# A change to a kernel

A Trainium2 kernel in Tile for eight cores. Each change is traced through the code before it is run; then its result is given, and at the end why.

## The inputs

From the reference program:

~~~python
kernel_name = 'mk_recurrent_d1_jaxref_r8_108117'
~~~

The reference program's inputs, by name, type and shape, before any split over the cores:

~~~text
L0_attn_x: bfloat16 [8, 512, 128]
L0_attn_Wq: bfloat16 [128, 128]
L0_attn_bq: bfloat16 [128]
L0_attn_Wdown: bfloat16 [128, 32]
L0_attn_bdown: bfloat16 [32]
L0_attn_Wup: bfloat16 [32, 256]
L0_attn_bup: bfloat16 [256]
L0_attn_Wout: bfloat16 [128, 128]
L0_attn_bout: bfloat16 [128]
L0_ffn_ln1_weight: bfloat16 [128]
L0_ffn_ln1_bias: bfloat16 [128]
L0_ffn_ln2_weight: bfloat16 [128]
L0_ffn_ln2_bias: bfloat16 [128]
L0_ffn_qkv_weight: bfloat16 [192, 128]
L0_ffn_proj_weight: bfloat16 [128, 128]
L0_ffn_router_weight: bfloat16 [128, 8]
L0_ffn_moe_w1: bfloat16 [8, 128, 256]
L0_ffn_moe_w2: bfloat16 [8, 256, 128]
~~~

## The kernel

This version passes the check below.

~~~python
import numpy as np
import ml_dtypes
from concourse import bass, mybir
from concourse import libnrt
BF = mybir.dt.bfloat16
F32 = mybir.dt.float32
HF = mybir.dt.float16
ACT = mybir.ActivationFunctionType
ALU = mybir.AluOpType
AX = mybir.AxisListType
EPS = 1e-05
CAP = 1280.0
NEG = -1.0e30
def input_shard_spec():
    return {"L0_attn_x": (None, ("core_a", "core_b", "hbm"), None)}
def _constants():
    p = np.arange(128)
    ident = np.eye(128, dtype=np.float32)
    same = p[:, None] // 32 == p[None, :] // 32
    strict = (same & (p[:, None] < p[None, :])).astype(np.float32)
    incl = (same & (p[:, None] <= p[None, :])).astype(np.float32)
    ind = np.zeros((128, 2, 8), np.float32)
    for sh in range(2):
        for s4 in range(4):
            ind[s4 * 32 : (s4 + 1) * 32, sh, sh * 4 + s4] = 1.0
    lo = np.zeros((4, 4, 8), np.float32)
    hi = np.zeros((4, 8, 8), np.float32)
    for s in range(4):
        lo[s, s + 1 :, :] = NEG
        hi[s, s + 5 :, :] = NEG
    mask = np.broadcast_to(np.concatenate([lo.reshape(-1), hi.reshape(-1)]), (128, 384))
    packed = np.concatenate([ident, strict, incl, ind.reshape(128, 16), mask], axis=1)
    pre = np.zeros((8, 64, 2, 128), np.float32)
    for c in range(8):
        for c2 in range(8):
            for s2 in range(8):
                for s in range(8):
                    if s2 < s or (s2 == s and c2 < c):
                        pre[c, c2 * 8 + s2, s // 4, (s % 4) * 32 : (s % 4 + 1) * 32] = 1.0
    return packed.astype(ml_dtypes.bfloat16), pre.reshape(8, 64, 256).astype(ml_dtypes.bfloat16)
def _routes(arm):
    rank = arm.logical % 8
    base = arm.logical - rank
    phys = [libnrt.logical_to_physical_core_id(base + r) for r in range(8)]
    masks = {r: libnrt.get_dma_mask_from_physical(phys[r], phys[0]) for r in range(1, 8)}
    return rank, libnrt.PhysicalAddress.from_phys(phys[0]), masks
def kernel(tc, ins, outs):
    nc = tc.nc
    out = outs[0]
    I = {k.replace("L0_", ""): v for k, v in ins.items()}
    packed_np, pre_np = _constants()
    packed_d = nc.inline_tensor(packed_np, name="packed_consts")
    pre_d = nc.inline_tensor(pre_np, name="prefix_masks")
    groups = [list(range(8))]
    isq = float(1.0 / np.sqrt(8.0))
    with (
        tc.sbuf_pool(name="sb", bufs=1) as sb,
        tc.psum_pool(name="psh", bufs=1) as psh,
        tc.psum_pool(name="psa", bufs=3) as psa,
        tc.psum_pool(name="psb", bufs=3) as psb,
    ):
        written_order = tc.manual_schedule(
            engines={mybir.EngineType.PE, mybir.EngineType.Activation, mybir.EngineType.DVE})
        written_order.__enter__()
        def T(shape, dt, name):
            return sb.tile(shape, dt, name=name)
        def A(shape, dt=F32):
            return psa.tile(shape, dt, tag="a", name="a")
        def B(shape, dt=F32):
            return psb.tile(shape, dt, tag="b", name="b")
        x = T([128, 4, 128], BF, "x")
        nc.sync.dma_start(
            out=x[:].rearrange("p (sh c) h -> p sh (c h)", sh=2),
            in_=I["attn_x"][:, :, :].rearrange("(sh s) (bh bl) h -> (s bh) sh (bl h)", sh=2, bl=2))
        cst = T([128, 784], BF, "cst")
        nc.scalar.dma_start(out=cst[:], in_=packed_d[:, :])
        ident = cst[:, 0:128]
        strict = cst[:, 128:256]
        incl = cst[:, 256:384]
        ind = cst[:, 384:400].rearrange("p (i s) -> p i s", i=2)
        mask_lo = cst[:, 400:528]
        mask_hi = cst[:, 528:784]
        wqkv = T([96, 2, 128], BF, "wqkv")
        nc.sync.dma_start(out=wqkv[:], in_=I["ffn_qkv_weight"][:, :].rearrange("(a o) h -> o a h", a=2))
        lnv = T([128, 4], BF, "lnv")
        for k, n in enumerate(["ffn_ln1_weight", "ffn_ln1_bias"]):
            nc.gpsimd.dma_start(out=lnv[:, k : k + 1], in_=I[n][:].unsqueeze(1))
        wdown = T([128, 32], BF, "wdown")
        nc.sync.dma_start(out=wdown[:], in_=I["attn_Wdown"][:, :])
        bdown = T([128, 1], BF, "bdown")
        nc.vector.memset(bdown[:], 1.0)
        nc.gpsimd.dma_start(out=bdown[0:32, :], in_=I["attn_bdown"][:].unsqueeze(1))
        wup = T([128, 256], BF, "wup")
        nc.gpsimd.memset(wup[:], 0.0)
        nc.sync.dma_start(out=wup[0:32, :], in_=I["attn_Wup"][:, :])
        nc.sync.dma_start(out=wup[32:33, :], in_=I["attn_bup"][:].unsqueeze(0))
        wq = T([128, 128], BF, "wq")
        nc.sync.dma_start(out=wq[:], in_=I["attn_Wq"][:, :])
        brow = T([128, 512], BF, "brow")
        nc.gpsimd.memset(brow[:], 0.0)
        nc.sync.dma_start(out=brow[0:1, 0:128], in_=I["attn_bq"][:].unsqueeze(0))
        wproj = T([128, 128], BF, "wproj")
        nc.sync.dma_start(out=wproj[:], in_=I["ffn_proj_weight"][:, :])
        w1 = T([128, 8, 256], BF, "w1")
        nc.sync.dma_start(out=w1[:], in_=I["ffn_moe_w1"][:, :, :].rearrange("e h f -> h e f"))
        w2 = T([128, 8, 2, 128], BF, "w2")
        nc.sync.dma_start(out=w2[:], in_=I["ffn_moe_w2"][:, :, :].rearrange("e (f a) h -> f e a h", a=2))
        wout = T([128, 128], BF, "wout")
        nc.sync.dma_start(out=wout[:], in_=I["attn_Wout"][:, :])
        bout = T([128, 128], BF, "bout")
        nc.sync.dma_start(out=bout[:], in_=I["attn_bout"][:].unsqueeze(0).to_broadcast([128, 128]))
        V, S, P, G = nc.vector, nc.scalar, nc.tensor, nc.gpsimd
        S.preload_act_table_set("natural_log_exp_and_others")
        wdT = T([128, 128], BF, "wdT")
        V.memset(wdT[:], 0.0)
        fill = T([128, 512], BF, "fill")
        V.memset(fill[:], 0.0)
        ones = T([128, 128], BF, "ones")
        V.memset(ones[:], 0.0)
        V.memset(ones[0:1, :], 1.0)
        eps1 = T([128, 2], F32, "eps1")
        V.memset(eps1[:, 0:1], EPS * EPS)
        V.memset(eps1[:, 1:2], EPS)
        idh = T([128, 128], HF, "idh")
        def warm(n, cols=512):
            warm_ps = B([128, cols])
            for _ in range(n):
                P.matmul(warm_ps[:], fill[:, 0:128], fill[:, 0:cols], start=True, stop=True)
        def mm(o, lhsT, rhs, start, stop):
            return P.matmul(o, lhsT, rhs, start=start, stop=stop, skip_group_check=True)
        def stats(src, n, name):
            st = T([128, n, 6], F32, name + "_st")
            mv = T([128, n, 2], F32, name + "_mv")
            for i in range(n):
                V.bn_stats(st[:, i, :], src[:, i, :])
            for i in range(n):
                V.bn_aggr(mv[:, i, :], st[:, i, :])
            return mv
        lnf = T([128, 4], F32, "lnf")
        xn = T([128, 4, 128], HF, "xn")
        xm = T([128, 4, 128], HF, "xm")
        lnT = T([128, 512], HF, "lnT")
        qk2 = T([128, 8, 128], HF, "qk2")
        v2 = T([128, 8, 8, 8], HF, "v2")
        xnT = T([128, 512], BF, "xnT")
        lv = T([128, 2, 4], F32, "lv")
        rs = T([128, 2, 4], F32, "rs")
        mvs = [stats(x[:, 2 * sh : 2 * sh + 2, :], 2, f"ln1{sh}") for sh in range(2)]
        warm(7)
        V.tensor_copy(lnf[:, 0:2], lnv[:, 0:2])
        tpd = B([32, 128], BF)
        P.transpose(tpd[:], wdown[:], ident)
        def root(v, sh, exp):
            t = slice(2 * sh, 2 * sh + 2)
            if exp:
                S.activation(rs[:, v, t], lv[:, v, t], ACT.Exp, scale=-0.5)
            elif v:
                S.activation(lv[:, 1, t], mvs[sh][:, :, 1], ACT.Ln, bias=eps1[:, 1:2])
            else:
                S.activation(lv[:, 0, t], mvs[sh][:, :, 1], ACT.Ln, bias=eps1[:, 0:1], scale=1.0 + EPS)
        root(0, 0, False)
        S.copy(idh[:], ident)
        root(0, 0, True)
        root(0, 1, False)
        root(1, 0, False)
        root(0, 1, True)
        root(1, 1, False)
        S.copy(wdT[0:32, :], tpd[:])
        S.activation(rs[:, 1, :], lv[:, 1, :], ACT.Exp, scale=-0.5)
        def normalise(eng, dst, v, i):
            eng.tensor_scalar(dst[:, i, :], x[:, i, :], mvs[i // 2][:, i % 2, 0:1], rs[:, v, i : i + 1],
                              op0=ALU.subtract, op1=ALU.mult)
        wt = T([128, 2, 192], BF, "wt")
        wtp = [A([128, 96], BF) for hh in range(2)]
        tv = [wtp[hh][:].rearrange("p (g c) -> p g c", g=2) for hh in range(2)]
        for hh in range(2):
            P.transpose(wtp[hh][:], wqkv[:, hh, :], ident[0:96, 0:96])
        lnT_ps = [A([128, 256], HF), B([128, 256], HF)]
        for i in range(4):
            normalise(V, xm, 0, i)
            P.transpose(lnT_ps[i // 2][:].rearrange("h (s bl bh) -> h bl s bh", s=4, bl=2)[:, i % 2], xm[:, i, :], idh[:])
        for hh in range(2):
            S.copy(wt[:, hh, 0:64].rearrange("p (g c) -> p g c", g=2), tv[hh][:, :, 0:32])
            S.copy(wt[:, hh, 64:128].rearrange("p (g q d) -> p g q d", g=2, q=4),
                   tv[hh][:, :, 32:40].unsqueeze(2).to_broadcast([128, 2, 4, 8]))
        for sh in range(2):
            S.activation(lnT[:, sh * 256 : (sh + 1) * 256], lnT_ps[sh][:], ACT.Identity,
                         bias=lnf[:, 1:2], scale=lnf[:, 0:1])
        pw = B([128, 2, 256])
        mm(pw[:, 0], wdT[:], wup[:], True, True)
        mm(pw[:, 1], bdown[:].to_broadcast([128, 128]), wup[:], True, True)
        for i in range(4):
            normalise(V, xn, 1, i)
        wpn = T([128, 2, 128], BF, "wpn")
        for j in range(2):
            G.tensor_copy(wpn[:, :, j * 64 : (j + 1) * 64].rearrange("p a (d c) -> p a d c", d=8),
                          wproj[:].rearrange("p (a c d) -> p a d c", a=2, c=8))
        wp = T([128, 2, 2, 128], BF, "wp")
        G.memset(wp[:], 0.0)
        for k, n in enumerate(["ffn_ln2_weight", "ffn_ln2_bias"]):
            nc.gpsimd.dma_start(out=lnv[:, k + 2 : k + 3], in_=I[n][:].unsqueeze(1))
        wr = T([128, 8], BF, "wr")
        nc.gpsimd.dma_start(out=wr[:], in_=I["ffn_router_weight"][:, :])
        pre = T([64, 2, 128], BF, "pre")
        pid = nc.gpsimd.partition_id()
        nc.gpsimd.dma_start(
            out=pre[:], in_=pre_d[bass.ds(pid, 1), :, :].rearrange("a k (i t) -> (a k) i t", i=2))
        G.tensor_copy(lnf[:, 2:4], lnv[:, 2:4])
        iota8 = T([128, 4, 2, 8], F32, "iota8")
        G.iota(iota8[:], pattern=[[0, 8], [1, 8]], base=0, channel_multiplier=0, allow_small_or_imprecise_dtypes=True)
        def qk_heads(sh):
            pq = A([128, 4, 128])
            for s in range(4):
                for hh in range(2):
                    mm(pq[hh * 64 : (hh + 1) * 64, s, :], lnT[:, (sh * 4 + s) * 64 : (sh * 4 + s + 1) * 64],
                       wt[:, hh, 0:128], True, True)
            return pq
        def qk_evac(sh, pq):
            S.copy(qk2[:, sh * 4 : sh * 4 + 4, :], pq[:])
        wkv = T([128, 256], BF, "wkv")
        def kv_weights(lo):
            for c, p, dst in ((0, 128, wkv[:, 0:256]), (1, 1, brow[0:1, 256:512])):
                pwv = pw[0:p, c].rearrange("p (g c) -> p g c", c=16)
                if lo:
                    S.copy(dst[:, 0:128].rearrange("p (g d) -> p g d", d=8), pwv[:, :, 0:8])
                else:
                    S.copy(dst[:, 128:256].rearrange("p (d g) -> p d g", d=8),
                           pwv[:, :, 8:16].rearrange("p g d -> p d g"))
        for hh in range(2):
            V.tensor_copy(wt[:, hh, 128:192].rearrange("p (d g q) -> p d g q", d=8, g=2),
                          tv[hh][:, :, 40:48].rearrange("p g d -> p d g").unsqueeze(3).to_broadcast([128, 8, 2, 4]))
        pq0 = qk_heads(0)
        qk_evac(0, pq0)
        tp = B([128, 512], HF)
        for i in range(4):
            P.transpose(tp[:, i * 128 : (i + 1) * 128], xn[:, i, :], idh[:])
        V.tensor_copy(xnT[:], tp[:])
        pq1 = qk_heads(1)
        kv_weights(True)
        qk_evac(1, pq1)
        def v_heads():
            pq = A([128, 8, 64])
            for s in range(8):
                for hh in range(2):
                    mm(pq[hh * 64 : (hh + 1) * 64, s, :], lnT[:, s * 64 : (s + 1) * 64], wt[:, hh, 128:192], True, True)
            return pq
        st = {}
        def products(sh):
            nt, mask = ((4, mask_lo), (8, mask_hi))[sh]
            pr = T([128, 4, nt, 64], HF, f"pr2_{sh}")
            V.tensor_tensor(
                pr[:], qk2[:, sh * 4 : sh * 4 + 4, 0:64].unsqueeze(2).to_broadcast([128, 4, nt, 64]),
                qk2[:, 0:nt, 64:128].unsqueeze(1).to_broadcast([128, 4, nt, 64]), op=ALU.mult)
            st[sh] = (nt, mask, pr)
        def pair_scores(sh, d0=0, d1=8):
            nt, mask, pr = st[sh][:3]
            if d0 == 0:
                sc = A([128, 4, nt, 8])
                st[sh] += (sc,)
                mm(sc[:].rearrange("p s t h -> p (s t h)"), ident, mask, True, False)
            sc = st[sh][3]
            scf = sc[:].rearrange("p s t h -> p (s t h)")
            for d in range(d0, d1):
                mm(scf, idh[:], pr[:].rearrange("p s t (h d) -> p (s t h) d", d=8)[:, :, d], False, d == 7)
            if d1 == 8:
                st[sh] = (nt, sc)
        def softmax(sh):
            nt, sc = st[sh]
            nm = T([128, 4, 8], BF, f"nm2_{sh}")
            V.tensor_reduce(nm[:], sc[:].rearrange("p s t h -> p s h t"), axis=AX.X, op=ALU.max, negate=True)
            mm(sc[:], ident, nm[:].unsqueeze(2).to_broadcast([128, 4, nt, 8]), False, True)
            e2 = T([128, 4, nt, 8], HF, f"e2_{sh}")
            S.activation(e2[:].rearrange("p s t h -> p (s t h)"), sc[:].rearrange("p s t h -> p (s t h)"),
                         ACT.Exp, scale=isq)
            st[sh] = (nt, e2)
        def denominator(sh):
            nt, e2 = st[sh]
            ao = A([128, 5, 64])
            zp = ao[:, 4, 0:32].rearrange("p (s h) -> p s h", h=8)
            for t in range(nt):
                mm(zp, idh[:], e2[:, :, t, :], t == 0, t == nt - 1)
            rz = T([128, 4, 8], F32, f"rz2_{sh}")
            S.activation(rz[:], zp, ACT.Ln)
            S.activation(rz[:], rz[:], ACT.Exp, scale=-1.0)
            st[sh] = (nt, e2, ao, rz)
        def values(sh, t0, t1):
            nt, e2, ao, rz = st[sh]
            for t in range(t0, t1):
                s0 = max(t - 4 * sh, 0)
                pv = T([128, 4 - s0, 8, 8], HF, f"pv{sh}_{t}")
                V.tensor_tensor(
                    pv[:], e2[:, s0:4, t, :].unsqueeze(2).to_broadcast([128, 4 - s0, 8, 8]),
                    v2[:, t].unsqueeze(1).to_broadcast([128, 4 - s0, 8, 8]), op=ALU.mult)
                mm(ao[:, s0:4, :], idh[:], pv[:].rearrange("p s d h -> p s (d h)"), t == 0, t == nt - 1)
        h1 = [psh.tile([128, 2, 128], F32, name=f"h1_{k}") for k in range(2)]
        xl = T([128, 4, 128], HF, "xl")
        l2T = T([128, 512], HF, "l2T")
        def project(sh):
            nt, e2, ao, rz = st[sh]
            aos = T([128, 4, 64], HF, f"aos{sh}")
            V.tensor_tensor(
                aos[:].rearrange("p s (d h) -> p s d h", d=8), ao[:, 0:4, :].rearrange("p s (d h) -> p s d h", d=8),
                rz[:].unsqueeze(2).to_broadcast([128, 4, 8, 8]), op=ALU.mult)
            aoT = T([128, 2, 128], HF, f"aoT{sh}")
            tp = A([128, 2, 128], HF)
            for m in range(2):
                P.transpose(tp[:, m, :], aos[:, 2 * m : 2 * m + 2, :].rearrange("p s c -> p (s c)"), idh[:])
            S.copy(aoT[:], tp[:])
            st[sh] = aoT
        def project_out(sh):
            aoT = st[sh]
            for s4 in range(4):
                for bl in range(2):
                    for hh in range(2):
                        c0 = hh * 64 + bl * 32
                        mm(h1[sh][s4 * 32 : (s4 + 1) * 32, bl, :], aoT[:, s4 // 2, c0 : c0 + 32],
                           wp[:, hh, s4 % 2, :], False, hh == 1)
        def ln2_stats(sh):
            mv2 = stats(h1[sh], 2, f"ln2{sh}")
            rb = T([128, 2], F32, f"rb{sh}")
            S.activation(rb[:], mv2[:, :, 1], ACT.Ln, bias=eps1[:, 1:2])
            S.activation(rb[:], rb[:], ACT.Exp, scale=-0.5)
            st[sh] = (mv2, rb)
        nmr = T([128, 2], F32, "nmr")
        def ln2_apply(sh):
            mv2, rb = st[sh]
            if sh == 0:
                V.scalar_tensor_tensor(nmr[:], mv2[:, :, 0], -1.0, rb[:], op0=ALU.mult, op1=ALU.mult)
            for i in range(2):
                if sh == 0:
                    S.activation(xl[:, i, :], h1[0][:, i, :], ACT.Identity, bias=nmr[:, i : i + 1], scale=rb[:, i : i + 1])
                else:
                    V.tensor_scalar(xl[:, 2 + i, :], h1[1][:, i, :], mv2[:, i, 0:1], rb[:, i : i + 1],
                                    op0=ALU.subtract, op1=ALU.mult)
        def ln2_transpose(sh):
            tp = A([128, 256], HF)
            for i in range(2):
                P.transpose(tp[:, i * 128 : (i + 1) * 128], xl[:, 2 * sh + i, :], idh[:])
            S.activation(l2T[:, sh * 256 : (sh + 1) * 256], tp[:], ACT.Identity, bias=lnf[:, 3:4], scale=lnf[:, 2:3])
        def logits(sh):
            lg = A([128, 2, 8])
            for i in range(2):
                mm(lg[:, i, :], l2T[:, (2 * sh + i) * 128 : (2 * sh + i + 1) * 128], wr[:], True, True)
            st[sh] = lg
        mx = T([128, 4, 8], F32, "mx")
        mi = T([128, 4, 8], mybir.dt.uint32, "mi")
        pick = T([128, 4, 2, 8], F32, "pick")
        sel = T([128, 2, 2, 8], BF, "sel")
        self_ = sel[:].rearrange("p a b e -> p (a b) e")
        def route(sh):
            lg = st[sh]
            for i in range(2):
                V.max(mx[:, 2 * sh + i, :], lg[:, i, :])
            for i in range(2):
                V.max_index(mi[:, 2 * sh + i, :], mx[:, 2 * sh + i, :], lg[:, i, :])
        def select():
            V.tensor_tensor(pick[:], iota8[:], mi[:, :, 0:2].unsqueeze(3).to_broadcast([128, 4, 2, 8]), op=ALU.is_equal)
            V.tensor_tensor(self_, pick[:, :, 0], pick[:, :, 1], op=ALU.add)
        q1 = T([128, 4, 128], BF, "q1")
        k1 = T([128, 4, 128], BF, "k1")
        v1 = T([128, 4, 128], BF, "v1")
        e1 = T([128, 4, 16, 9, 16], BF, "e1")
        rz1 = T([128, 4, 16], F32, "rz1")
        nm1 = T([128, 4, 16], BF, "nm1")
        pr1 = [T([128, 2048], BF, f"pr1_{i}") for i in range(4)]
        every = [pr1[k][:].rearrange("p (r f) -> p r f", r=8) for k in range(2)]
        av = T([128, 4, 128], BF, "av")
        def heads(dst, w, c, evac=True):
            pq = B([128, 4, 128])
            mm(pq[:], ones[:], brow[:, c : c + 128].unsqueeze(1).to_broadcast([128, 4, 128]), True, False)
            for i in range(4):
                mm(pq[:, i, :], xnT[:, i * 128 : (i + 1) * 128], w, False, i == 3)
            if evac:
                S.copy(dst[:], pq[:])
            return pq
        def qk(eng, i, h0, h1_):
            n = h1_ - h0
            eng.tensor_tensor(
                pr1[i][:, h0 * 128 : h1_ * 128].rearrange("p (h g d) -> p h g d", h=n, g=16),
                q1[:, i, h0 * 8 : h1_ * 8].rearrange("p (h d) -> p h d", d=8).unsqueeze(2).to_broadcast([128, n, 16, 8]),
                k1[:, i, :].rearrange("p (g d) -> p g d", d=8).unsqueeze(1).to_broadcast([128, n, 16, 8]),
                op=ALU.mult)
        sc1 = {}
        def fold_products(i):
            v = pr1[i][:].rearrange("p (c d) -> p c d", d=8)
            G.tensor_tensor(v[:, :, 0:4], v[:, :, 0:4], v[:, :, 4:8], op=ALU.add)
        def scores(i, d0, d1):
            first = i // 2 not in sc1
            if first:
                sc1[i // 2] = B([128, 2, 256])
            for d in range(d0, d1):
                mm(sc1[i // 2][:, i % 2, :], ident, pr1[i][:].rearrange("p (c d) -> p c d", d=8)[:, :, d],
                   first and d == 0, False)
        def row_max(k):
            t = slice(2 * k, 2 * k + 2)
            V.tensor_reduce(nm1[:, t, :], sc1[k][:].rearrange("p i (h g) -> p i h g", g=16), axis=AX.X, op=ALU.max, negate=True)
        def shift(k):
            t = slice(2 * k, 2 * k + 2)
            mm(sc1[k][:], ident, nm1[:, t, :].rearrange("p i h -> p (i h)").unsqueeze(2).to_broadcast([128, 32, 16]),
               False, True)
        def exp1(k):
            t = slice(2 * k, 2 * k + 2)
            return S.activation(e1[:, t, :, 8, :].rearrange("p i h g -> p (i h) g"),
                                sc1[k][:].rearrange("p i (h g) -> p (i h) g", g=16), ACT.Exp, scale=isq)
        def weigh(eng, i, h0=0, h1_=16):
            n = h1_ - h0
            eng.tensor_tensor(
                e1[:, i, h0:h1_, 0:8, :], e1[:, i, h0:h1_, 8:9, :].to_broadcast([128, n, 8, 16]),
                v1[:, i, :].rearrange("p (d g) -> p d g", d=8).unsqueeze(1).to_broadcast([128, n, 8, 16]),
                op=ALU.mult)
        oc1 = {}
        e1p = T([128, 4, 144, 8], BF, "e1p")
        def fold(eng, i):
            v = e1[:, i].rearrange("p h d g -> p (h d) g")
            eng.tensor_tensor(e1p[:, i], v[:, :, 0:8], v[:, :, 8:16], op=ALU.add)
        quarter = set()
        def fold2(eng, i):
            eng.tensor_tensor(e1p[:, i, :, 0:4], e1p[:, i, :, 0:4], e1p[:, i, :, 4:8], op=ALU.add)
            quarter.add(i)
        def gather1(i):
            k = i // 2
            first = k not in oc1
            if first:
                oc1[k] = B([128, 2, 144])
            n = 4 if i in quarter else 8
            for g in range(n):
                mm(oc1[k][:, i % 2, :], ident, e1p[:, i, :, g], first and g == 0, not first and g == n - 1)
        def divide1(k):
            t = slice(2 * k, 2 * k + 2)
            rz = rz1[:, t, :].rearrange("p i h -> p (i h)")
            o = oc1[k][:].rearrange("p i (h d) -> p (i h) d", d=9)
            V.reciprocal(rz, o[:, :, 8])
            V.tensor_tensor(av[:, t, :].rearrange("p i (h d) -> p (i h) d", d=8), o[:, :, 0:8],
                            rz.unsqueeze(2).to_broadcast([128, 32, 8]), op=ALU.mult)
        avT = T([128, 512], BF, "avT")
        so = T([128, 4, 128], BF, "so")
        def output_transpose():
            tp = B([128, 512], BF)
            for i in range(4):
                P.transpose(tp[:, i * 128 : (i + 1) * 128], av[:, i, :], ident)
            V.tensor_copy(avT[:], tp[:])
        def output1():
            pso = B([128, 4, 128])
            for i in range(4):
                mm(pso[:, i, :], avT[:, i * 128 : (i + 1) * 128], wout[:], True, True)
            V.tensor_tensor(so[:], pso[:], bout[:].unsqueeze(1).to_broadcast([128, 4, 128]), op=ALU.add)
        gl = T([128, 2, 8, 2, 256], BF, "gl")
        w1v = w1[:].rearrange("p e (f a) -> p e a f", a=2)
        ov = out[:, :, :].rearrange("(sh s) (r bh bl) h -> sh s bh r (bl h)", sh=2, r=8, bl=2)
        w_ = T([128, 4, 8], F32, "w_")
        def fc1(k, e):
            f1 = A([128, 2, 256])
            for a in range(2):
                mm(f1[:, a, :], w1v[:, e, a, :], l2T[:, k * 256 : (k + 1) * 256], True, True)
            return S.activation(gl[:, k, e], f1[:], ACT.Gelu_apprx_tanh)
        f2s, fws = {}, {}
        def fc2(k, i, eg, e0=0, e1=4, banks=1):
            if e0 == 0:
                f2s[k, i, eg] = [(A if k else B)([128, 4 // banks, 128]) for _ in range(banks)]
            n = 4 // len(f2s[k, i, eg])
            for e in range(e0, e1):
                for a in range(2):
                    mm(f2s[k, i, eg][e // n][:, e % n, :], gl[:, k, eg * 4 + e, a, i * 128 : (i + 1) * 128],
                       w2[:, eg * 4 + e, a, :], a == 0, a == 1)
        def scale(k, i, eg, nv=4):
            f2 = f2s[k, i, eg]
            n = 4 // len(f2)
            fw = T([128, 4, 128], BF, f"fw{k}{eg}{i}")
            fws[k, i, eg] = fw
            w4 = w_[:, 2 * k + i, eg * 4 : eg * 4 + 4]
            if nv:
                V.tensor_tensor(fw[:, 0:nv], f2[0][:, 0:nv], w4[:, 0:nv].unsqueeze(2).to_broadcast([128, nv, 128]), op=ALU.mult)
            for e in range(nv, 4):
                S.activation(fw[:, e, :], f2[e // n][:, e % n, :], ACT.Copy, scale=w4[:, e : e + 1])
        def pair(eng, k, i, eg):
            fw = fws[k, i, eg]
            eng.tensor_tensor(fw[:, 0:2], fw[:, 0:2], fw[:, 2:4], op=ALU.add)
        def acc(k, i, eg, n=2):
            for e in range(n):
                mm(h1[k][:, i, :], ident, fws[k, i, eg][:, e, :], False, eg == 1 and e == n - 1)
        gate = T([128, 4, 128], BF, "gate")
        def silu(k, i0, i1):
            t = slice(2 * k + i0, 2 * k + i1)
            S.activation(gate[:, t, :], h1[k][:, i0:i1, :], ACT.Silu)
        def gated(k, i0, i1):
            t = slice(2 * k + i0, 2 * k + i1)
            V.tensor_tensor(gate[:, t, :], gate[:, t, :], so[:, t, :], op=ALU.mult)
        def residual(k, i0, i1):
            t = slice(2 * k + i0, 2 * k + i1)
            V.tensor_tensor(every[k][:, 0, i0 * 128 : i1 * 128], gate[:, t, :].rearrange("p i h -> p (i h)"),
                            x[:, t, :].rearrange("p i h -> p (i h)"), op=ALU.add)
        def store_own(k):
            nc.sync.dma_start(out=ov[k][:, :, 0, :], in_=every[k][:, 0, :])
        def store(k):
            queues = ((nc.sync, nc.scalar, nc.sync, nc.gpsimd), (nc.scalar, nc.sync, nc.scalar, nc.sync))[k]
            for s, eng in enumerate(queues):
                eng.dma_start(out=ov[k, s][:, 1:8, :], in_=every[k][s * 32 : (s + 1) * 32, 1:8, :])
        products(0)
        v_ps = v_heads()
        heads(q1, wq[:], 0)
        heads(k1, wkv[:, 0:128], 256)
        S.copy(v2[:].rearrange("p t d h -> p t (d h)"), v_ps[:])
        pair_scores(0)
        products(1)
        qk(G, 1, 8, 16)
        qk(G, 3, 0, 16)
        fold_products(3)
        kv_weights(False)
        pair_scores(1, 0, 2)
        softmax(0)
        pair_scores(1, 2, 8)
        qk(V, 0, 0, 16)
        denominator(0)
        scores(0, 0, 4)
        softmax(1)
        v1_ps = heads(v1, wkv[:, 128:256], 384, False)
        values(0, 0, 4)
        S.copy(v1[:], v1_ps[:])
        denominator(1)
        for k in range(2):
            mm(h1[k][:], idh[:], xn[:, 2 * k : 2 * k + 2, :], True, False)
        qk(V, 1, 0, 8)
        for hh in range(2):
            tp = B([128, 128], BF)
            P.transpose(tp[:], wpn[:, hh, :], ident)
            S.copy(wp[0:64, hh, 0, :], tp[0:64, :])
            S.copy(wp[64:128, hh, 1, :], tp[64:128, :])
        values(1, 0, 2)
        scores(0, 4, 5)
        values(1, 2, 4)
        project(0)
        scores(0, 5, 6)
        values(1, 4, 6)
        scores(0, 6, 7)
        values(1, 6, 8)
        project_out(0)
        qk(V, 2, 0, 8)
        scores(0, 7, 8)
        scores(1, 0, 1)
        project(1)
        ln2_stats(0)
        scores(1, 1, 5)
        qk(V, 2, 8, 16)
        project_out(1)
        scores(1, 5, 8)
        ln2_apply(0)
        ln2_stats(1)
        scores(2, 0, 4)
        row_max(0)
        ln2_transpose(0)
        scores(2, 4, 8)
        scores(3, 0, 4)
        ln2_apply(1)
        row_max(1)
        shift(0)
        logits(0)
        exp1(0)
        ln2_transpose(1)
        shift(1)
        weigh(G, 1, 8, 16)
        last_exp = exp1(1)
        route(0)
        logits(1)
        weigh(V, 0, 0, 2)
        S.preload_act_table_set("gelu_apprx_tanh_and_others")
        fc1(0, 0)
        warm(3, 256)
        route(1)
        select()
        fc1(0, 1)
        pc = A([8, 8])
        for i in range(4):
            last_pc = mm(pc[:], ind[:, i // 2, :], sel[:, i // 2, i % 2, :], i == 0, i == 3)
        weigh(V, 0, 2, 6)
        cnt = T([8, 8], BF, "cnt")
        counted = V.tensor_copy(cnt[:], pc[:])
        call = T([64, 8], BF, "call")
        exchange = tc.collective(replica_groups=groups, shared_outs=[call[:], pr1[0][:], pr1[1][:]], sems=3)
        cc = exchange.__enter__()
        inc = cc.remote_dma_broadcast_einops(call[:], cnt[:], remote_sem=cc.sems[0], repeat="R s e -> S (R s) e")
        sent = nc.cur_bb.bb.instructions[-1]
        cc.wait_inc(cc.sems[0], inc, acquire=[call[:]])
        after_sent = tc.issue_after(sent)
        after_sent.__enter__()
        dl = T([128, 4, 1], F32, "dl")
        th = T([128, 4, 1], F32, "th")
        w0 = T([128, 4, 8], F32, "w0")
        G.tensor_tensor(dl[:], mx[:, :, 0:1], mx[:, :, 1:2], op=ALU.subtract)
        G.tensor_tensor(w0[:], pick[:, :, 0], pick[:, :, 1], op=ALU.subtract)
        weigh(G, 2, 8, 16)
        rk = B([128, 2, 2, 8])
        mm(rk[:], strict, sel[:], True, False)
        mm(rk[:, :, 0, :], strict, sel[:, :, 1, :], False, False)
        mm(rk[:, :, 1, :], incl, sel[:, :, 0, :], False, False)
        weigh(V, 0, 6, 16)
        fold(V, 0)
        weigh(V, 1, 0, 8)
        fold(V, 1)
        fold2(G, 1)
        weigh(V, 2, 0, 8)
        fold(G, 2)
        S.activation(th[:], dl[:], ACT.Tanh, scale=0.5)
        for e in range(2, 5):
            fc1(0, e)
        gather1(0)
        fc1(0, 5)
        fc2(0, 0, 0, 0, 1)
        V.scalar_tensor_tensor(w0[:], w0[:], 0.5, th[:].to_broadcast([128, 4, 8]), op0=ALU.mult, op1=ALU.mult)
        weigh(V, 3, 0, 4)
        V.scalar_tensor_tensor(w0[:], self_, 0.5, w0[:], op0=ALU.mult, op1=ALU.add)
        weigh(V, 3, 4, 16)
        fc1(0, 6)
        fc2(0, 0, 0, 1, 4)
        fc1(0, 7)
        for sh in range(2):
            mm(rk[:, sh], pre[:, sh, :], call[:].unsqueeze(1).to_broadcast([64, 2, 8]), False, sh == 1)
        V.scalar_tensor_tensor(w_[:], rk[:].rearrange("p a b e -> p (a b) e"), CAP, w0[:], op0=ALU.is_lt, op1=ALU.mult)
        fc1(1, 0)
        fc1(1, 1)
        gather1(1)
        divide1(0)
        fold(V, 3)
        scale(0, 0, 0)
        fold2(G, 3)
        pair(G, 0, 0, 0)
        fold2(V, 2)
        fc1(1, 2)
        fc2(0, 1, 0, 0, 2)
        fc1(1, 3)
        fc2(0, 1, 0, 2, 4)
        fc1(1, 4)
        scale(0, 1, 0)
        pair(G, 0, 1, 0)
        fc1(1, 5)
        fc1(1, 6)
        fc2(0, 0, 1, 0, 2)
        fc1(1, 7)
        S.preload_act_table_set("silu_and_others")
        fc2(0, 0, 1, 2, 4)
        gather1(2)
        gather1(3)
        scale(0, 0, 1)
        divide1(1)
        pair(G, 0, 0, 1)
        fc2(0, 1, 1)
        scale(0, 1, 1)
        fc2(1, 1, 0)
        scale(1, 1, 0, 0)
        pair(G, 1, 1, 0)
        output_transpose()
        fc2(1, 0, 0)
        scale(1, 0, 0, 0)
        fc2(1, 0, 1)
        scale(1, 0, 1)
        output1()
        acc(0, 0, 0)
        acc(0, 1, 0)
        acc(0, 0, 1)
        acc(0, 1, 1, 4)
        fc2(1, 1, 1, banks=2)
        silu(0, 0, 2)
        gated(0, 0, 2)
        scale(1, 1, 1, 2)
        residual(0, 0, 2)
        acc(1, 1, 0)
        acc(1, 0, 0, 4)
        acc(1, 0, 1, 4)
        acc(1, 1, 1, 4)
        silu(1, 0, 1)
        silu(1, 1, 2)
        gated(1, 0, 1)
        gated(1, 1, 2)
        residual(1, 0, 2)
        after_sent.__exit__(None, None, None)
        written_order.__exit__(None, None, None)
        for k in range(2):
            store_own(k)
        for arm in tc.SwitchCoreId([mybir.EngineType.Pool], n=128):
            rank, dst, masks = _routes(arm)
            for k in range(2):
                if rank:
                    cc.remote_dma(
                        every[k][:, rank, :], every[k][:, 0, :], remote_sem=cc.sems[1 + k],
                        pid=dst.pnc, routing_id=dst.rid, dma_engine_mask=masks[rank])
                else:
                    cc.wait_inc(cc.sems[1 + k], sum(bin(m).count("1") for m in masks.values()), acquire=[pr1[k][:]])
        for k in range(2):
            store(k)
        exchange.__exit__(None, None, None)
~~~

## The check

Each version is built for the chip and then run in the instruction-level simulator with its race detector on. The run must end, and the outputs must be finite and agree with the reference within bounds. A version can fail by a data race, a semaphore race, a deadlock, NaN or inf, wrong values, a read of memory that it has not written, or a refusal by the build. The simulator fills memory that was never written with NaN and refuses most reads of bytes that still belong to an earlier tile. Tile gives a tile its slot at its first write; tiles of one tag take their slots in the order in which the code first writes them, while other ready work may be reordered; a deadlock over slots is found when the kernel is built.

## Change 1, to the kernel above

~~~diff
--- before.py
+++ after.py
@@ -417,14 +417,15 @@
         def fold2(eng, i):
             eng.tensor_tensor(e1p[:, i, :, 0:4], e1p[:, i, :, 0:4], e1p[:, i, :, 4:8], op=ALU.add)
             quarter.add(i)
-        def gather1(i):
+        def gather1(i, g0=0, g1=8, folded=True):
             k = i // 2
             first = k not in oc1
             if first:
                 oc1[k] = B([128, 2, 144])
-            n = 4 if i in quarter else 8
-            for g in range(n):
-                mm(oc1[k][:, i % 2, :], ident, e1p[:, i, :, g], first and g == 0, not first and g == n - 1)
+            n = 4 if i in quarter else 8 if folded else 16
+            src = e1p[:, i] if folded else e1[:, i].rearrange("p h d g -> p (h d) g")
+            for g in range(g0, min(g1, n)):
+                mm(oc1[k][:, i % 2, :], ident, src[:, :, g], first and g == 0, i % 2 == 1 and g == n - 1)
         def divide1(k):
             t = slice(2 * k, 2 * k + 2)
             rz = rz1[:, t, :].rearrange("p i h -> p (i h)")
@@ -448,8 +449,8 @@
         w1v = w1[:].rearrange("p e (f a) -> p e a f", a=2)
         ov = out[:, :, :].rearrange("(sh s) (r bh bl) h -> sh s bh r (bl h)", sh=2, r=8, bl=2)
         w_ = T([128, 4, 8], F32, "w_")
-        def fc1(k, e):
-            f1 = A([128, 2, 256])
+        def fc1(k, e, pool=A):
+            f1 = pool([128, 2, 256])
             for a in range(2):
                 mm(f1[:, a, :], w1v[:, e, a, :], l2T[:, k * 256 : (k + 1) * 256], True, True)
             return S.activation(gl[:, k, e], f1[:], ACT.Gelu_apprx_tanh)
@@ -593,16 +594,18 @@
         mm(rk[:, :, 0, :], strict, sel[:, :, 1, :], False, False)
         mm(rk[:, :, 1, :], incl, sel[:, :, 0, :], False, False)
         weigh(V, 0, 6, 16)
-        fold(V, 0)
         weigh(V, 1, 0, 8)
         fold(V, 1)
         fold2(G, 1)
         weigh(V, 2, 0, 8)
         fold(G, 2)
         S.activation(th[:], dl[:], ACT.Tanh, scale=0.5)
-        for e in range(2, 5):
-            fc1(0, e)
-        gather1(0)
+        fc1(0, 2)
+        gather1(0, 0, 0, False)
+        fc1(0, 3, B)
+        gather1(0, 0, 8, False)
+        fc1(0, 4)
+        gather1(0, 8, 16, False)
         fc1(0, 5)
         fc2(0, 0, 0, 0, 1)
         V.scalar_tensor_tensor(w0[:], w0[:], 0.5, th[:].to_broadcast([128, 4, 8]), op0=ALU.mult, op1=ALU.mult)
@@ -623,7 +626,6 @@
         scale(0, 0, 0)
         fold2(G, 3)
         pair(G, 0, 0, 0)
-        fold2(V, 2)
         fc1(1, 2)
         fc2(0, 1, 0, 0, 2)
         fc1(1, 3)
@@ -637,6 +639,7 @@
         fc1(1, 7)
         S.preload_act_table_set("silu_and_others")
         fc2(0, 0, 1, 2, 4)
+        fold2(V, 2)
         gather1(2)
         gather1(3)
         scale(0, 0, 1)
~~~

### Trace

1. The diff, hunk by hunk.
 - `gather1` gains `g0`, `g1` and `folded`, a source that may be `e1` instead of `e1p`, and a stop flag on `i % 2 == 1`. It touches `oc1[k]`, tag "b" of PSUM.
 - `fc1` gains `pool=A`, so its `f1` may take tag "b".
 - `fold(V, 0)` goes. `e1p[:, 0]` is then neither written nor needed.
 - The loop over `fc1(0, 2..4)` and `gather1(0)` becomes `fc1(0, 2)`, `gather1(0, 0, 0, False)`, `fc1(0, 3, B)`, `gather1(0, 0, 8, False)`, `fc1(0, 4)`, `gather1(0, 8, 16, False)`.
 - `fold2(V, 2)` moves to just before `gather1(2)`.

2. Shapes of the new source. `e1[:, i]` is [128, 16, 9, 16]; `"p h d g -> p (h d) g"` gives [128, 144, 16], and `src[:, :, g]` is 144 columns at a step of 16 bf16 elements. The output `oc1[0][:, 0, :]` has 144 fp32 columns. The operand is bf16 in SBUF, as is `ident`, so it is legal for TensorE. The partition dimension is dim 0 alone. The sum over 16 values of g replaces fold (8+8) plus 8 matmuls, so the mathematical sum is the same. This closes.

3. Are all of `e1[:, 0]` bytes written before the gather? `exp1(0)` writes index 8 of the d axis for tiles 0 and 1. `weigh(V, 0, 0, 2)`, `weigh(V, 0, 2, 6)` and `weigh(V, 0, 6, 16)` write d 0 to 7 for heads 0 to 15. All stand earlier in the code, and Tile tracks these reads. This closes on `weigh(V, 0, 6, 16)`.

4. Does anything else still read `e1p[:, 0]`? `gather1(0, ..., False)` reads `e1`; `gather1(1)`, (2) and (3) read their own `i`. `quarter` receives 1, 3 and 2, never 0. No read is left dangling.

5. Stop flags. In the old code, `gather1(1)` stopped at g = 3 and `gather1(0)` never did. With `i % 2 == 1` the same calls stop: `gather1(1)` and `gather1(3)`. On this chip the Trainium skill's PSUM page says the last-matmul flag has no observable effect. This closes.

6. Start flags, by hand. The question is which matmul starts the group in `oc1[0]`.
 - `gather1(0, 0, 0, False)`: k = 0, `first` is True, `oc1[0] = B([128, 2, 144])`. n = 16 and the loop is `range(0, min(0, 16))`, which is empty. No matmul is issued.
 - `gather1(0, 0, 8, False)`: `first = k not in oc1` is now False. At g = 0 the start flag is `first and g == 0`, that is False. Trips 1 to 7 are False too.
 - `gather1(0, 8, 16, False)`: `first` is False, g runs 8 to 15, all False.
 - `gather1(1)`: `first` is False, g runs 0 to 3, all False.
 Every matmul into `oc1[0]` therefore lacks the start flag. For k = 1, `gather1(2)` still finds `first` True and starts at g = 0.

7. What does that do? The Trainium skill's PSUM page states that a matmul without the first flag adds where the written bit is set and overwrites where it is clear, and that the bits belong to physical PSUM. So `oc1[0]` adds to whatever the bank's previous owner left in columns 0 to 287, if that owner set their bits. `skip_group_check=True` in `mm` asks for the group check to be skipped.

8. Which owner? Tag "b" has three slots. First writes near the end: `sc1[0]`, `v1_ps`, the two `tp` tiles of `wpn`, `sc1[1]`, the `warm(3, 256)` tile, `rk`, `f1` of `fc1(0, 3, B)`, then `oc1[0]`. `rk` stays live until `w_` is formed, later in the code. So `oc1[0]` takes one of the two other slots: the one `f1` used, or the third.
 - If the last owner is `f1`, `sc1[0]` or `sc1[1]`, each wrote 512 columns. After `sc1[0]` or `sc1[1]` all bits in columns 0 to 287 are set; after `f1`, whose second start cleared the bank's bits, only those of columns 256 to 287 are; the leftovers are fc1 outputs or shifted scores, which are not zero.
 - If it is the `warm` tile, `warm_ps` holds products of `fill`, which is zero, in columns 0 to 255 with bits set. Its start flag cleared the bits of columns 256 to 511, so those would be overwritten. The sum would then come out right by accident.
 A strict rotation over three slots would give `oc1[0]` the `warm` slot. The printed lines do not fix the choice: the slot is picked among those free, and `sc1[0]`, `sc1[1]` and the `warm` tile are released at nearby points.

9. Effect when the leftovers are not zero. `divide1(0)` reads `o[:, :, 8]` for the reciprocal and `o[:, :, 0:8]` for the product. Leftover scores or fc1 values in both spoil `av[:, 0:2]`, then `avT`, `so`, the gate and the first half of the output. The values stay finite unless a denominator lands on zero. A simulator that treats an accumulate as a read could instead object to the earlier tile's bytes; no line shown decides that.

10. Slots and deadlock. `fc1(0, 3, B)` is freed by its gelu, which depends on nothing later. `rk`, `oc1[0]` and `fc2(0, 0, 0)` then fill the three slots. `rk` ends at `w_`, which waits for `call` and the PE matmuls with `pre`; neither needs a further "b" tile. `divide1(0)` and `scale(0, 0, 0)` free the others before `fc2(0, 1, 0)` must proceed. No cycle is found.

11. The move of `fold2(V, 2)`. It still follows `fold(G, 2)` and precedes `gather1(2)`, and `quarter.add(2)` runs before `n` is computed, so n = 4. On DVE it follows `scale(0, 1, 0)` and precedes `scale(0, 0, 1)`. `gather1(2)` waits only for it, and `fold2(V, 2)` needs no PSUM slot. This closes. The collective and its semaphores are untouched.

12. Weighing. The one fault is the lost start flag: the empty call creates `oc1[0]`, and the later calls no longer see `first`. The first wrong access is the g = 0 matmul of `gather1(0, 0, 8, False)`, which adds to a former tile's sums. Finite but wrong values are the most likely outcome. A refusal over earlier bytes ranks second. An accidental pass remains if the slot last held the zeros of `warm`.

Verdict before the run: it gives wrong values (chance of passing: 25 in 100).

### Result

The version read memory that it had not written, or went out of bounds.

~~~text
concourse.bass_interp.WorkerFailure: Worker process crashed during simulation: 1 (exit code 1), 2 (exit code 1), 3 (exit code 1), 4 (exit code 1), 5 (exit code 1), 6 (exit code 1), 7 (exit code 1), 8 (exit code 1)
Worker 1 raised RuntimeError: Attempt to read data for psum tensor b_622 (id: 37) accessed memory that's potentially conflicting with
- b_573 (line 70, id: 32)
(The other workers' errors are in this exception's `raised`, and on stderr.)
~~~

## Trying a fix

Steps 6 and 7 found this fault. `b_622` is likely `oc1[0]`, and `b_573` an earlier owner of its slot. Without a start flag, the add reads the earlier tile's bytes. The repair must start the bank at the first matmul issued, whichever call created the tile.

~~~diff
--- before.py
+++ after.py
@@ -426,5 +426,5 @@
             src = e1p[:, i] if folded else e1[:, i].rearrange("p h d g -> p (h d) g")
             for g in range(g0, min(g1, n)):
-                mm(oc1[k][:, i % 2, :], ident, src[:, :, g], first and g == 0, i % 2 == 1 and g == n - 1)
+                mm(oc1[k][:, i % 2, :], ident, src[:, :, g], i % 2 == 0 and g == 0, i % 2 == 1 and g == n - 1)
         def divide1(k):
             t = slice(2 * k, 2 * k + 2)
~~~

The g = 0 matmul of tiles 0 and 2 now starts its bank; tiles 1 and 3 follow without a start and overwrite their disjoint columns, whose bits are clear. The second call for tile 0 begins at g = 8, so it does not restart. No tile or slot is added. A small risk remains in the borrowed "b" tile of `fc1(0, 3, B)` or in a later fault that the crash hid. Chance of passing: 91 in 100.

The patched version passed the check.

The run confirms that the start flag closes the refusal; the patched version was not run on a chip. This is a cure: the bank starts at a matmul that is really issued, and no wait is added. Nothing of the change is given up, and no other printed place needs the mend. The forecast's "The second call for tile 0 begins at g = 8" is false: that is the third call, since the empty one comes first.

## Why change 1 failed

The stated check decides the case: the simulator refuses most reads of bytes that still belong to an earlier tile, and an unstarted matmul adds, hence reads, where the written bit is set. Before the change, the call that created the tile also issued g = 0.

If the slot last held the `warm` tile, a chip would likely compute the right sum in the failing version: by the Trainium skill's PSUM page it would add to zeros or overwrite.

The trace in hindsight. Step 6 found the real cause. The errors that misled the forecast are in steps 9 and 12. Step 9 said of a refusal over earlier bytes that "no line shown decides that", but the check itself says the simulator "refuses most reads of bytes that still belong to an earlier tile". That rule decides whichever slot `oc1[0]` takes, since each owner that step 8 considers had left bits set in columns 0 to 287, which the matmuls into `oc1[0]` touch.

Step 12 then called finite but wrong values most likely, although strict rotation in step 8 gave the `warm` slot and zeros. Counting the PSUM tiles from 1 in creation order also leads to the `warm` tile as the likely earlier owner. The accidental pass that step 12 kept open could not survive the check either, because the read is refused whatever the value is. The refusal should have stood first. Step 10 found no deadlock, and the passing run of the patched version agrees. Step 11 said that `gather1(2)` waits only for `fold2(V, 2)`. That is false, though it did not matter here: the call also opens `oc1[1]`, whose first write needs a free "b" slot.

To carry over. When a change splits an accumulation into several calls, follow the start flag into the first call that really issues a matmul. If none starts the tile, and the bytes where it accumulates still belong to an earlier tile and have their written bits set, this simulator refuses the accumulate as a read of the earlier tile's bytes, even if they are zeros.
